# Graph attention layer with batch norm, residual and layer norm

A Trainium2 kernel in Tile, and a series of changes to it. Each change is traced through the code, then its result is given.

The kernel first projects all nodes into a key and value table `kvd` in DRAM, while the first eight groups of edges get their source rows of `x` directly. The main loop then handles groups of up to eight 128-edge tiles: one-hot matrices select the queries and sum the messages on TensorE, VectorE forms products and scores, and ScalarE does `Exp` and most PSUM copies. Work on several groups is staggered within one iteration, and tiles rotate through tagged pools whose slots and tracked accesses order the engines; `tc.manual_schedule()` keeps the written order on each engine. Checks on the destination order set a flag that selects the general path `any_order`. A last loop applies batch norm, the residual and the layer norm and writes `out`.

## The reference

~~~python
import numpy as np
import jax
import jax.numpy as jnp
def _softmax(x, axis=-1):
    return jax.nn.softmax(x, axis=axis)
def _gelu(x):
    return jax.nn.gelu(x, approximate=True)
def _silu(x):
    return jax.nn.silu(x)
def _sigmoid(x):
    return jax.nn.sigmoid(x)
def _layernorm(x, axis=-1, eps=1e-05):
    m = jnp.mean(x, axis=axis, keepdims=True)
    v = jnp.var(x, axis=axis, keepdims=True)
    return (x - m) / jnp.sqrt(v + eps)
def _scatter_add(tgt, idx, src, axis=0):
    return tgt.at[idx].add(src)
def _segment_sum(src, seg, n):
    return jax.ops.segment_sum(src, seg, n)
kernel_name = 'mk_gnn_resnorm_d1_gnn_r8_36cd62'
def setup_inputs(seed: int=0):
    np.random.seed(seed)
    _w = jnp.asarray
    def _rec_inputs():
        import jax
        import jax.numpy as jnp
        _gk = jax.random.key(seed)
        x = -0.000202 + 1 * jax.random.normal(jax.random.fold_in(_gk, 1), (12500, 128), jnp.float32)
        _s = jax.random.randint(jax.random.fold_in(_gk, 2), (100000,), 0, 12500, jnp.int32)
        _d = jax.random.randint(jax.random.fold_in(_gk, 3), (100000,), 0, 12500, jnp.int32)
        _loop = jnp.arange(12500, dtype=jnp.int32)
        src = jnp.concatenate([_s, _d, _loop])
        dst = jnp.concatenate([_d, _s, _loop])
        _o = jnp.argsort(dst, stable=True)
        src = src[_o]
        dst = dst[_o]
        edge_attr_128 = -4.21973e-05 + 0.999841 * jax.random.normal(jax.random.fold_in(_gk, 11), (212500, 128), jnp.float32)
        return (x, src, dst, edge_attr_128)
    x, src, dst, edge_attr_128 = _rec_inputs()
    def _L0_gnn_setup():
        import jax, jax.numpy as jnp
        import numpy as np
        NUM_HEADS = 8
        BN_EPS = 1e-05
        ATTN_EPS = 1e-06
        key = jax.random.key(seed)
        N, E, D = (6250, 75000, 128)
        ks = jax.random.split(key, 7)
        s = 1.0 / np.sqrt(D).astype(np.float32)
        return {'x': jax.random.normal(ks[0], (N, D), jnp.float32), 'edge_attr': jax.random.normal(ks[1], (E, D), jnp.float32), 'WQ': jax.random.normal(ks[2], (D, D), jnp.float32) * s, 'WK': jax.random.normal(ks[3], (D, D), jnp.float32) * s, 'WV': jax.random.normal(ks[4], (D, D), jnp.float32) * s, 'WE': jax.random.normal(ks[5], (D, D), jnp.float32) * s, 'bn_gamma': jnp.ones((D,), jnp.float32), 'bn_beta': jnp.zeros((D,), jnp.float32), 'edge_index': jax.random.randint(ks[6], (2, E), 0, N, dtype=jnp.int32)}
    _L0_gnn_all = _L0_gnn_setup()
    _L0_gnn_in = {k: v for k, v in _L0_gnn_all.items() if k in ('WQ', 'WK', 'WV', 'WE', 'bn_gamma', 'bn_beta')}
    del _L0_gnn_all
    return {'x': x, 'src': src, 'dst': dst, 'edge_attr_128': edge_attr_128, 'L0_gnn_WQ': _L0_gnn_in['WQ'], 'L0_gnn_WK': _L0_gnn_in['WK'], 'L0_gnn_WV': _L0_gnn_in['WV'], 'L0_gnn_WE': _L0_gnn_in['WE'], 'L0_gnn_bn_gamma': _L0_gnn_in['bn_gamma'], 'L0_gnn_bn_beta': _L0_gnn_in['bn_beta']}
def reference(x, src, dst, edge_attr_128, L0_gnn_WQ, L0_gnn_WK, L0_gnn_WV, L0_gnn_WE, L0_gnn_bn_gamma, L0_gnn_bn_beta):
    import jax
    import jax.numpy as jnp
    def _L0_gnn_ref(x, edge_attr, WQ, WK, WV, WE, bn_gamma, bn_beta, edge_index):
        import jax, jax.numpy as jnp
        import numpy as np
        NUM_HEADS = 8
        BN_EPS = 1e-05
        ATTN_EPS = 1e-06
        N, D = x.shape
        H = NUM_HEADS
        dh = D // H
        Q = (x @ WQ).reshape(N, H, dh)
        K = (x @ WK).reshape(N, H, dh)
        V = (x @ WV).reshape(N, H, dh)
        Eh = (edge_attr @ WE).reshape(-1, H, dh)
        src, dst = (edge_index[0], edge_index[1])
        score = K[src] * Q[dst] / jnp.sqrt(jnp.float32(dh)) * Eh
        score = jnp.exp(jnp.clip(score.sum(-1, keepdims=True), -5.0, 5.0))
        msg = V[src] * score
        wV = jax.ops.segment_sum(msg, dst, num_segments=N)
        Z = jax.ops.segment_sum(score, dst, num_segments=N)
        h_attn = (wV / (Z + ATTN_EPS)).reshape(N, D)
        h = x + h_attn
        mean = h.mean(axis=0)
        var = jnp.mean((h - mean) ** 2, axis=0)
        return (h - mean) * jax.lax.rsqrt(var + BN_EPS) * bn_gamma + bn_beta
    edge_index = jnp.stack([src, dst])
    x = _layernorm(x + _L0_gnn_ref(x, edge_attr_128, L0_gnn_WQ, L0_gnn_WK, L0_gnn_WV, L0_gnn_WE, L0_gnn_bn_gamma, L0_gnn_bn_beta, edge_index), axis=-1)
    return x
_drawn_inputs = setup_inputs
def setup_inputs(seed=0):
    import zlib
    import numpy as np
    out = dict(_drawn_inputs(seed))
    spreads = {'L0_gnn_bn_gamma': (1.0, 0.2), 'L0_gnn_bn_beta': (0.0, 0.1)}
    factors = {}
    for name, (base, spread) in spreads.items():
        noise = np.random.default_rng([zlib.crc32(name.encode()), seed]).standard_normal(out[name].shape)
        drawn = base * np.exp(spread * noise) if base else spread * noise
        out[name] = jnp.asarray(drawn.astype(out[name].dtype))
    for name, factor in factors.items():
        out[name] = (out[name] * factor).astype(out[name].dtype)
    return out
~~~

## The kernel

This version passes the check below.

~~~python
from contextlib import ExitStack
import concourse.bass as bass
import concourse.tile as tile
from concourse import mybir
from concourse.bass import ds
from concourse._compat import with_exitstack
F32 = mybir.dt.float32
BF16 = mybir.dt.bfloat16
I32 = mybir.dt.int32
AF = mybir.ActivationFunctionType
OP = mybir.AluOpType
AX = mybir.AxisListType
ET = mybir.EngineType
P = 128
H = 8
DH = 16
W = P + H
G = 8
CH = 500
NSLOT = 8
NX = 8
EARLY = 5
def plan(N, E):
    T = -(-E // P)
    last = [5, 4, 2, 2]
    n, r = divmod(T - sum(last), G)
    assert n > 1
    if r == 1:
        last[0] += 1
    sizes = [G] * n + [r] * (r > 1) + last
    starts = [sum(sizes[:g]) for g in range(len(sizes))]
    NCH = N // CH
    assert N % CH == 0
    due = {}
    thr = [0.0] * len(sizes)
    for j in range(NCH):
        need = (CH * (j + 1) + 64) * E
        g = next((g for g, t in enumerate(starts) if t * P * N >= need), None)
        if g is not None:
            due.setdefault(g, []).append(j)
            thr[g] = float(CH * (j + 1))
    return sizes, starts, NCH, due, thr
@with_exitstack
def gnn_kernel(
    ctx: ExitStack,
    tc: tile.TileContext,
    x: bass.AP,
    xT: bass.AP,
    src: bass.AP,
    dst: bass.AP,
    dstb: bass.AP,
    eaT: bass.AP,
    wq: bass.AP,
    wk: bass.AP,
    wv: bass.AP,
    we: bass.AP,
    gamma: bass.AP,
    beta: bass.AP,
    thr: bass.AP,
    out: bass.AP,
    slow_only: bool = False,
):
    nc = tc.nc
    N, D = out.shape
    T = src.shape[1]
    NG = dstb.shape[1]
    sizes, starts, NCH, due, _ = plan(N, T * P)
    assert D == P and NG == len(sizes)
    ctx.enter_context(tc.manual_schedule())
    consts = ctx.enter_context(tc.tile_pool(name="consts", bufs=1))
    dram = ctx.enter_context(tc.tile_pool(name="dram", bufs=1, space=bass.MemoryType.DRAM))
    rows = ctx.enter_context(tc.tile_pool(name="rows", bufs=1))
    lps = ExitStack()
    wp = lps.enter_context(tc.tile_pool(name="work", bufs=2))
    psp = lps.enter_context(tc.tile_pool(name="psum", bufs=1, space=bass.MemoryType.PSUM))
    kvd = dram.tile([N, 2 * P], F32, name="kvd")
    nxg = min(NX, sum(k == G for k in sizes))
    srcs = consts.tile([P, T], I32, name="srcs")
    nc.scalar.dma_start(srcs[:, :nxg * G], src[:, :nxg * G])
    w_kv = consts.tile([P, 2 * P], F32, name="w_kv")
    nc.sync.dma_start(w_kv[:, :P], wk)
    nc.sync.dma_start(w_kv[:, P:], wv)
    hx = consts.tile([P, N + P], F32, name="hx")
    cut = min(26 * G, sizes.count(G) * G)
    loaded = [0]
    def load_xT(upto):
        while loaded[0] < min(upto, N):
            c = loaded[0]
            n = min(512 if c < 1024 else 1024, N - c)
            nc.sync.dma_start(hx[:, c:c + n], xT[:, c:c + n])
            loaded[0] += n
    load_xT(1024)
    base_i = consts.tile([P, NG], I32, name="base_i")
    rel_i = consts.tile([P, T], I32, name="rel_i")
    rel = rel_i.bitcast(F32)
    thr_s = consts.tile([1, NG], F32, name="thr_s")
    w_q = consts.tile([P, P], F32, name="w_q")
    w_e = consts.tile([P, P], F32, name="w_e")
    gb = consts.tile([P, 2], F32, name="gb")
    def load_rest():
        nc.scalar.dma_start(base_i, bass.AP(tensor=dstb.tensor, offset=dstb.offset, ap=[[0, P], [1, NG]]))
        nc.scalar.dma_start(rel_i[:, :cut], dst[:, :cut])
        nc.scalar.dma_start(w_q, wq)
        nc.scalar.dma_start(w_e, we)
        nc.scalar.dma_start(srcs[:, nxg * G:cut], src[:, nxg * G:cut])
    def load_last():
        nc.scalar.dma_start(rel_i[:, cut:], dst[:, cut:])
        nc.scalar.dma_start(srcs[:, cut:], src[:, cut:])
        nc.scalar.dma_start(gb[:, 0:1], gamma)
        nc.scalar.dma_start(gb[:, 1:2], beta)
        nc.scalar.dma_start(thr_s, thr)
    io_i = consts.tile([P, P], I32, name="io_i")
    nc.gpsimd.iota(io_i, pattern=[[1, P]], base=0, channel_multiplier=0)
    pi_i = consts.tile([P, 1], I32, name="pi_i")
    nc.gpsimd.iota(pi_i, pattern=[[0, 1]], base=0, channel_multiplier=1)
    iota = consts.tile([P, P], F32, name="iota")
    nc.vector.tensor_copy(iota, io_i)
    piota = consts.tile([P, 1], F32, name="piota")
    nc.vector.tensor_copy(piota, pi_i)
    ident = consts.tile([P, P], F32, name="ident")
    nc.vector.tensor_scalar(ident, iota, piota, None, op0=OP.is_equal)
    ident_b = consts.tile([P, P], BF16, name="ident_b")
    nc.vector.tensor_copy(ident_b, ident)
    cent = consts.tile([P, P], F32, name="cent")
    nc.vector.tensor_scalar(cent, ident, -1.0 / P, None, op0=OP.add)
    ones = consts.tile([P, 1], F32, name="ones")
    nc.vector.memset(ones, 1.0)
    eps = consts.tile([P, 1], F32, name="eps")
    nc.vector.memset(eps, 1e-5)
    nc.vector.memset(hx[:, N:], 0.0)
    stats = consts.tile([P, NCH, 6], F32, name="stats")
    KV, XG, SLOT, PAIR = {}, {}, {}, {}
    free = list(range(NSLOT))
    pending = list(range(nxg, NG))
    table = [False]
    def slot(i):
        return rows.tile([P, 2 * G * P], F32, name=f"slot{i}")
    def kv_view(g, t):
        SLOT[g] = t[0]
        v = t[1].rearrange("p (g d) -> p g d", d=2 * P)
        KV[g] = lambda a, b, c, n=P: v[:, a:b, c:c + n]
    def gather(out, table, e):
        nc.gpsimd.indirect_dma_start(out=out, out_offset=None, in_=table,
                                     in_offset=bass.IndirectOffsetOnAxis(ap=srcs[:, e:e + 1], axis=0))
    def load_kv():
        while free and pending and table[0]:
            g = pending.pop(0)
            i = free.pop(0)
            kv_view(g, (i, slot(i)))
            for j in range(sizes[g]):
                gather(KV[g](j, j + 1, 0, 2 * P).rearrange("p a d -> p (a d)"), kvd, starts[g] + j)
    for g in range(nxg):
        if g % 2 == 0:
            PAIR[g // 2] = free.pop(0)
            t = slot(PAIR[g // 2])
        XG[g] = t[:, (g % 2) * G * P:(g % 2 + 1) * G * P].rearrange("p (g d) -> p g d", d=P)
        for j in range(G):
            gather(XG[g][:, j, :], x, g * G + j)
    turn = [0]
    def evac(o, i, act=None):
        turn[0] += 1
        if act or (act is None and turn[0] % 2):
            nc.scalar.activation(o, i, AF.Copy)
        else:
            nc.vector.tensor_copy(o, i)
    def wide():
        t = psp.tile([P, 4, P], F32, name=("ps_e", "ps_q")[turn[0] % 2], bufs=2)
        return t.rearrange("p (a b) d -> p a (b d)", b=2)
    def turned():
        return psp.tile([P, 4, P], F32, name="ps_t", bufs=2)
    XT = {}
    def turn_x(g, a, act=None):
        XT[g, a] = wp.tile([P, 4, P], F32, name="xt", bufs=2)
        ps = turned()
        for j in range(4):
            nc.tensor.transpose(ps[:, j, :], XG[g][:, a + j, :], ident)
        evac(XT[g, a], ps, act)
    def project(g, a, ps_kv, act=None):
        for c in (0, 2):
            ps = ps_kv()
            for j in (0, 1):
                nc.tensor.matmul(ps[:, j, :], XT[g, a][:, c + j, :], w_kv, start=True, stop=True)
            evac(KV[g](a + c, a + c + 2, 0, 2 * P), ps, act)
        if a and (g % 2 or g == nxg - 1):
            free.append(PAIR[g // 2])
            load_kv()
    def within(f, g):
        if 0 <= g < NG:
            f(g)
    runs = []
    for g, k in enumerate(sizes):
        if runs and runs[-1][2] == k and runs[-1][1] - runs[-1][0] < 26:
            runs[-1][1] = g + 1
        else:
            runs.append([g, g + 1, k])
    def vw(a, r):
        return a[:, starts[r[0]]:starts[r[0]] + (r[1] - r[0]) * r[2]].rearrange("p (g k) -> p g k", k=r[2])
    def bc(a, r):
        return a[:, r[0]:r[1], None].to_broadcast([P, r[1] - r[0], r[2]])
    base_f = consts.tile([P, NG], F32, name="base_f")
    lim = consts.tile([P, NG], F32, name="lim")
    keep = consts.tile([P, NG], F32, name="keep")
    carry = consts.tile([P, NG], F32, name="carry")
    def locate():
        nc.vector.tensor_copy(base_f, base_i)
        nc.vector.tensor_sub(lim[:, :NG - 1], base_f[:, 1:], base_f[:, :NG - 1])
        nc.vector.memset(lim[:, NG - 1:], float(P))
        nc.vector.tensor_scalar(keep, lim, piota, None, op0=OP.is_gt)
        nc.vector.tensor_scalar(carry, lim, piota, None, op0=OP.is_equal)
        nc.vector.tensor_scalar(lim, lim, float(P - 1), None, op0=OP.min)
    def place(r):
        nc.vector.tensor_copy(vw(rel, r), vw(rel_i, r))
        nc.vector.tensor_tensor(vw(rel, r), vw(rel, r), bc(base_f, r), op=OP.subtract)
    bad = consts.tile([P, len(runs) + 1], F32, name="bad")
    bad_i = consts.tile([1, 1], I32, name="bad_i")
    def check(i):
        tmp = wp.tile([P, 26, G], F32, name="tmp", bufs=1)
        if i < len(runs):
            r = runs[i]
            v = tmp[:, :r[1] - r[0], :r[2]]
            nc.vector.tensor_tensor(v, vw(rel, r), bc(lim, r), op=OP.is_gt)
            nc.vector.scalar_tensor_tensor(v, vw(rel, r), 0.0, v, op0=OP.is_lt, op1=OP.add,
                                           accum_out=bad[:, i:i + 1])
        elif i == len(runs):
            t = wp.tile([1, NG], F32, name="tmp1", bufs=1)
            nc.vector.memset(bad[:, i:], 0.0)
            nc.vector.tensor_tensor(t, base_f[0:1, :], thr_s, op=OP.is_lt)
            nc.vector.tensor_reduce(bad[0:1, i:], t, axis=AX.X, op=OP.add)
        elif i == len(runs) + 1:
            t = wp.tile([P, 1], F32, name="bad1", bufs=1)
            nc.vector.tensor_reduce(t, bad, axis=AX.X, op=OP.add)
            if slow_only:
                nc.vector.memset(t, 1.0)
            ps = psp.tile([P, P], F32, name="ps_m", bufs=1)
            nc.tensor.matmul(ps[0:1, 0:1], t, ones, start=True, stop=True)
            nc.vector.tensor_copy(bad_i, ps[0:1, 0:1])
    B4 = 4 * P
    NY = -(-N // B4)
    XR = {}
    todo = list(range(NY))
    def width(i):
        return min(B4, N - i * B4)
    def load_x():
        t = slot(free.pop(0))
        for k in range(4):
            if todo:
                i = todo.pop(0)
                XR[i] = t[:, k * B4:(k + 1) * B4]
                nc.sync.dma_start(XR[i][:, :width(i)], xT[:, i * B4:i * B4 + width(i)])
    EA, OH, OT, Q3, XW, BASE, MSG, QE, EH, OS, AT, AGG, OB = ({} for _ in range(13))
    def nt(g):
        return sizes[g]
    def halves(g):
        n = nt(g)
        return [(0, min(4, n))] + ([(4, n)] if n > 4 else [])
    def load(g):
        n = nt(g)
        EA[g] = wp.tile([P, G, P], F32, name="ea", bufs=3)
        nc.sync.dma_start(EA[g][:, :n, :].rearrange("p a b -> p (a b)"),
                          eaT[:, starts[g] * P:(starts[g] + n) * P])
    def project_main(g):
        half = [rows.tile([P, 4, 2 * P], F32, name="t", bufs=4) for _ in range(2)]
        KV[g] = lambda a, b, c, n=P: half[a // 4][:, a % 4:a % 4 + b - a, c:c + n]
        turn_x(g, 0, True)
        turn_x(g, 4, True)
        yield
        for a in (0, 4):
            project(g, a, lambda: turned().rearrange("p (a b) d -> p a (b d)", b=2), True)
            yield
    def q_window(g):
        b = nc.values_load(base_i[0:1, g:g + 1], engines=(ET.Activation,), min_val=0, max_val=N,
                           skip_runtime_bounds_check_because="a node id")
        BASE[g] = b
        XW[g] = wp.tile([P, P], F32, name="xw", bufs=5)
        nc.scalar.activation(XW[g], hx[:, ds(b, P)], AF.Copy)
    def onehot(g):
        n = nt(g)
        OB[g] = wp.tile([P, G, P], BF16, name="ob", bufs=2)
        nc.vector.tensor_tensor(OB[g][:, :n, :], iota[:, None, :].to_broadcast([P, n, P]),
                                rel[:, starts[g]:starts[g] + n, None].to_broadcast([P, n, P]), op=OP.is_equal)
    def transposes(g):
        n = nt(g)
        OT[g] = wp.tile([P, G, P], BF16, name="ot", bufs=2)
        ps = psp.tile([P, G, P], BF16, name="ps_t", bufs=2)
        for j in range(n):
            nc.tensor.transpose(ps[:, j, :], OB[g][:, j, :], ident_b)
        nc.scalar.activation(OT[g][:, :n, :], ps[:, :n, :], AF.Copy)
        OH[g] = wp.tile([P, G, P], F32, name="oh", bufs=3)
        nc.scalar.activation(OH[g][:, :n, :], OB[g][:, :n, :], AF.Copy)
    PQ, QR = {}, {}
    def q_mm(g):
        PQ[g] = psp.tile([P, P], F32, name="ps_m", bufs=1)
        nc.tensor.matmul(PQ[g], XW[g], w_q, start=True, stop=True)
    def q_hi(g):
        Q3[g] = wp.tile([P, 3, P], BF16, name="q3", bufs=2)
        nc.scalar.activation(Q3[g][:, 0, :], PQ[g], AF.Copy, scale=0.25)
    def q_mid(g):
        QR[g] = wp.tile([P, P], F32, name="qr", bufs=2)
        nc.vector.scalar_tensor_tensor(QR[g], PQ[g], 0.25, Q3[g][:, 0, :], op0=OP.mult, op1=OP.subtract)
        nc.scalar.activation(Q3[g][:, 1, :], QR[g], AF.Copy)
    def q_lo(g):
        nc.vector.tensor_sub(Q3[g][:, 2, :], QR[g], Q3[g][:, 1, :])
    def ehqe(g):
        steps = project_main(g) if g < nxg and g not in SLOT else iter(())
        next(steps, None)
        within(q_mm, g + 1)
        QE[g], EH[g] = [], []
        for a, b in halves(g):
            next(steps, None)
            eh = psp.tile([P, 4, P], F32, name="ps_e", bufs=2)
            qe = psp.tile([P, 4, P], F32, name="ps_q", bufs=2)
            for j in range(a, b):
                for k in range(3):
                    nc.tensor.matmul(qe[:, j - a, :], OT[g][:, j, :], Q3[g][:, k, :],
                                     start=(k == 0), stop=(k == 2))
            for j in range(a, b):
                nc.tensor.matmul(eh[:, j - a, :], EA[g][:, j, :], w_e, start=True, stop=True)
            QE[g].append(qe)
            EH[g].append(eh)
    PR, SS, RZ = {}, {}, {}
    def products(g):
        PR[g] = wp.tile([P, G, P], F32, name="p", bufs=1)
        for i, (a, b) in enumerate(halves(g)):
            nc.vector.tensor_tensor(PR[g][:, a:b, :], KV[g](a, b, 0), QE[g][i][:, :b - a, :], op=OP.mult)
        for i, (a, b) in enumerate(halves(g)):
            nc.vector.tensor_tensor(PR[g][:, a:b, :], PR[g][:, a:b, :], EH[g][i][:, :b - a, :], op=OP.mult)
    def scores(g):
        n = nt(g)
        SS[g] = wp.tile([P, G, H], F32, name="s", bufs=2)
        nc.vector.tensor_reduce(SS[g][:, :n, :], PR[g][:, :n, :].rearrange("p t (h d) -> p t h d", d=DH),
                                axis=AX.X, op=OP.add)
    def clip_exp(g):
        n = nt(g)
        nc.vector.tensor_scalar(SS[g][:, :n, :], SS[g][:, :n, :], 5.0, -5.0, op0=OP.min, op1=OP.max)
        MSG[g] = wp.tile([P, G, W], F32, name="msg", bufs=1)
        nc.scalar.activation(MSG[g][:, :n, P:], SS[g][:, :n, :], AF.Exp)
    def message(g):
        for a, b in (halves(g) if g < nxg and g not in SLOT else [(0, sizes[g])]):
            nc.vector.tensor_tensor(
                MSG[g][:, a:b, :P].rearrange("p t (h d) -> p t h d", d=DH),
                KV[g](a, b, P).rearrange("p t (h d) -> p t h d", d=DH),
                MSG[g][:, a:b, P:, None].to_broadcast([P, b - a, H, DH]), op=OP.mult)
        if g in SLOT:
            free.append(SLOT[g])
            load_kv()
    def gather_sum(g):
        n = nt(g)
        AGG[g] = psp.tile([P, W], F32, name="ps_a", bufs=1)
        for j in range(n):
            if g and j == n - 1:
                nc.tensor.matmul(AGG[g][0:1, :], carry[:, g - 1:g], OS[g - 1], start=False, stop=False)
            nc.tensor.matmul(AGG[g], OH[g][:, j, :], MSG[g][:, j, :], start=(j == 0), stop=(j == n - 1))
    def sums_out(g):
        OS[g] = wp.tile([P, W], F32, name="os", bufs=2)
        nc.scalar.activation(OS[g], AGG[g], AF.Copy)
    def denom(g):
        RZ[g] = wp.tile([P, H], F32, name="rz", bufs=2)
        nc.vector.tensor_scalar(RZ[g], OS[g][:, P:], 1e-6, None, op0=OP.add)
    def recip(g):
        nc.vector.reciprocal(RZ[g], RZ[g])
    def attn(g):
        AT[g] = wp.tile([P, P], F32, name="at", bufs=2)
        nc.vector.scalar_tensor_tensor(
            AT[g].rearrange("p (h d) -> p h d", d=DH), OS[g][:, :P].rearrange("p (h d) -> p h d", d=DH),
            keep[:, g:g + 1], RZ[g][:, :, None].to_broadcast([P, H, DH]), op0=OP.mult, op1=OP.mult)
    def add_x(g):
        ps = psp.tile([P, P], F32, name="ps_m", bufs=1)
        nc.tensor.matmul(ps, AT[g], ident, start=True, stop=False)
        nc.tensor.matmul(ps, ident, XW[g], start=False, stop=True)
        nc.scalar.activation(hx[:, ds(BASE[g], P)], ps, AF.Copy)
    def bn_part(j):
        nc.vector.bn_stats(stats[:, j, :], hx[:, j * CH:(j + 1) * CH])
    def start_group(g):
        q_window(g)
        onehot(g)
        transposes(g)
    def split_q(g):
        q_hi(g)
        q_mid(g)
        q_lo(g)
    NB = -(-N // P)
    def table_rows(b):
        t = rows.tile([P, 4, 2 * P], F32, name="t", bufs=4)
        for q in range(b, min(b + 4, NB), 2):
            ps = wide()
            m = min(2, NB - q)
            for i in range(m):
                n = min(P, N - (q + i) * P)
                nc.tensor.matmul(ps[:n, i, :], hx[:, (q + i) * P:(q + i) * P + n], w_kv, start=True, stop=True)
            fl = min(m, N // P - q)
            if fl:
                evac(t[:, q - b:q - b + fl, :], ps[:, :fl, :])
            if fl < m:
                nc.vector.tensor_copy(t[:n, q - b + fl, :], ps[:n, fl, :])
        full = min(4, N // P - b)
        if full > 0:
            nc.sync.dma_start(kvd[b * P:(b + full) * P, :].rearrange("(c p) d -> p c d", p=P), t[:, :full, :])
        if b + 4 > N // P and N % P:
            r0 = N // P * P
            nc.sync.dma_start(kvd[r0:N, :], t[:N - r0, N // P - b, :])
    NQ = -(-NB // 4)
    early = min(EARLY, nxg)
    piece = {}
    for k in range(2 * early):
        piece.setdefault(3 + k * (NQ - 4) // (2 * early), []).append((k // 2, 4 * (k % 2)))
    for q in range(NQ):
        load_xT((q + 5) * 4 * P)
        if q == 2:
            load_rest()
        if q == NQ // 2:
            locate()
            place(runs[0])
        for g, a in piece.get(q, []):
            if a == 0:
                i = free.pop(0)
                kv_view(g, (i, slot(i)))
            turn_x(g, a)
        table_rows(4 * q)
        for g, a in piece.get(q, []):
            project(g, a, wide)
        if q == NQ - 2:
            within(load, 0)
        if q == NQ - 5:
            start_group(0)
            q_mm(0)
            split_q(0)
        if q == NQ - 2:
            start_group(1)
    within(q_window, 2)
    table[0] = True
    load_kv()
    within(load, 1)
    within(load, 2)
    ehqe(0)
    split_q(1)
    load_last()
    done = set()
    first_check, every = NG // 8, max(1, NG // (2 * len(runs) + 4))
    assert first_check + every * (len(runs) + 1) < NG
    for g in range(NG + 1):
        within(load, g + 3)
        within(sums_out, g - 1)
        within(ehqe, g + 1)
        within(q_hi, g + 2)
        within(products, g)
        within(scores, g)
        within(denom, g - 1)
        within(clip_exp, g)
        within(recip, g - 1)
        within(q_mid, g + 2)
        within(attn, g - 1)
        within(q_window, g + 3)
        within(onehot, g + 2)
        within(transposes, g + 2)
        within(q_lo, g + 2)
        within(message, g)
        for r in runs[1:]:
            if g == max(0, r[0] - 10):
                place(r)
        if g >= first_check and (g - first_check) % every == 0:
            check((g - first_check) // every)
        while free and todo and not pending:
            load_x()
        within(add_x, g - 1)
        within(gather_sum, g)
        for j in due.get(g, []):
            bn_part(j)
            done.add(j)
    for j in range(NCH):
        if j not in done:
            bn_part(j)
    lps.close()
    flag = nc.values_load(bad_i[0:1, 0:1], min_val=0, max_val=1 << 20,
                          skip_runtime_bounds_check_because="a count")
    with tc.If(flag != 0):
        any_order(tc, N, T, hx, xT, src, dst, eaT, w_q, w_e, kvd, dram, ident, stats, NCH)
    mv = consts.tile([P, 2], F32, name="mv")
    nc.vector.bn_aggr(mv, stats)
    ab = consts.tile([P, 2], F32, name="ab")
    nc.scalar.activation(ab[:, 0:1], mv[:, 1:2], AF.Sqrt, bias=eps)
    nc.vector.reciprocal(ab[:, 0:1], ab[:, 0:1])
    nc.vector.tensor_mul(ab[:, 0:1], ab[:, 0:1], gb[:, 0:1])
    nc.vector.tensor_mul(ab[:, 1:2], ab[:, 0:1], mv[:, 0:1])
    nc.vector.tensor_sub(ab[:, 1:2], gb[:, 1:2], ab[:, 1:2])
    fin = ctx.enter_context(tc.tile_pool(name="fin", bufs=3))
    fps = ctx.enter_context(tc.tile_pool(name="fps", bufs=8, space=bass.MemoryType.PSUM))
    Y, PY, V = {}, {}, {}
    def blocks(i):
        n = width(i)
        return [(k, min(P, n - k * P)) for k in range(-(-n // P))]
    def normed(i):
        c, n = i * B4, width(i)
        Y[i] = fin.tile([P, B4], F32, name="y", bufs=5)
        nc.vector.tensor_scalar(Y[i][:, :n], hx[:, c:c + n], ab[:, 0:1], ab[:, 1:2], op0=OP.mult, op1=OP.add)
    def residual(i):
        n = width(i)
        eng = nc.vector if i % 12 == 11 or i == NY - 1 else nc.gpsimd
        eng.tensor_tensor(Y[i][:, :n], Y[i][:, :n], XR[i][:, :n], op=OP.add)
    def centred(i):
        PY[i] = fps.tile([P, 4, P], F32, name="ps_y", bufs=8)
        for k, m in blocks(i):
            nc.tensor.matmul(PY[i][:m, k, :], Y[i][:, k * P:k * P + m], cent, start=True, stop=True)
    def variance(i):
        V[i] = fin.tile([P, 4], F32, name="v", bufs=5)
        sq = fin.tile([P, P], F32, name="sq")
        bl = blocks(i)
        if bl[-1][1] < P:
            nc.vector.memset(V[i], 1.0)
        for k, m in bl:
            nc.scalar.activation(sq[:m], PY[i][:m, k, :], AF.Square, accum_out=V[i][:m, k:k + 1])
        nc.scalar.activation(V[i][:, :len(bl)], V[i][:, :len(bl)], AF.Sqrt, bias=eps, scale=1.0 / P)
    def scaled(i):
        c = i * B4
        bl = blocks(i)
        nb, fb = len(bl), sum(m == P for _, m in bl)
        nc.vector.reciprocal(V[i][:, :nb], V[i][:, :nb])
        o = fin.tile([P, 4, P], F32, name="o")
        if fb:
            nc.vector.tensor_tensor(o[:, :fb, :], PY[i][:, :fb, :], V[i][:, :fb, None].to_broadcast([P, fb, P]),
                                    op=OP.mult)
            nc.sync.dma_start(out[c:c + fb * P, :].rearrange("(c p) d -> p c d", p=P), o[:, :fb, :])
        for k, m in bl[fb:]:
            nc.vector.tensor_scalar(o[:m, k, :], PY[i][:m, k, :], V[i][:m, k:k + 1], None, op0=OP.mult)
            nc.sync.dma_start(out[c + k * P:c + k * P + m, :], o[:m, k, :])
    for i in range(NY + 5):
        for f, k in ((normed, i), (residual, i), (centred, i - 1), (variance, i - 2), (scaled, i - 5)):
            if 0 <= k < NY:
                f(k)
def any_order(tc, N, T, hx, xT, src, dst, eaT, w_q, w_e, kvd, dram, ident, stats, NCH):
    nc = tc.nc
    NB = -(-N // P)
    qd = dram.tile([NB * P + P, P], F32, name="qd")
    acc = dram.tile([NB * P + P, W], F32, name="acc")
    with tc.tile_pool(name="ao", bufs=1) as ap, \
            tc.tile_pool(name="ao_ps", bufs=1, space=bass.MemoryType.PSUM) as pp:
        nc.sync.dma_start(hx[:, :N], xT)
        zero = ap.tile([P, W], F32, name="zero")
        nc.vector.memset(zero, 0.0)
        for b in range(NB + 1):
            nc.sync.dma_start(acc[b * P:(b + 1) * P, :], zero)
            qs = ap.tile([P, P], F32, name="qs", bufs=2)
            if b < NB:
                n = min(P, N + P - b * P)
                ps = pp.tile([P, P], F32, name="ps_q", bufs=2)
                nc.tensor.matmul(ps[:n], hx[:, b * P:b * P + n], w_q, start=True, stop=True)
                nc.vector.tensor_copy(qs[:n], ps[:n])
            else:
                nc.vector.memset(qs, 0.0)
            nc.sync.dma_start(qd[b * P:(b + 1) * P, :], qs)
        si = ap.tile([P, 1], I32, name="si")
        di = ap.tile([P, 1], I32, name="di")
        df = ap.tile([P, 1], F32, name="df")
        ea = ap.tile([P, P], F32, name="ea1")
        kv = ap.tile([P, 2 * P], F32, name="kv1")
        qe = ap.tile([P, P], F32, name="qe1")
        ac = ap.tile([P, W], F32, name="ac1")
        sel = ap.tile([P, P], F32, name="sel")
        s = ap.tile([P, H], F32, name="s1")
        msg = ap.tile([P, W], F32, name="msg1")
        with tc.For_i(0, T) as t:
            nc.sync.dma_start(si, src[:, ds(t, 1)])
            nc.sync.dma_start(di, dst[:, ds(t, 1)])
            nc.sync.dma_start(ea, eaT[:, ds(t * P, P)])
            nc.gpsimd.indirect_dma_start(out=kv, out_offset=None, in_=kvd,
                                         in_offset=bass.IndirectOffsetOnAxis(ap=si[:, :1], axis=0))
            nc.gpsimd.indirect_dma_start(out=qe, out_offset=None, in_=qd,
                                         in_offset=bass.IndirectOffsetOnAxis(ap=di[:, :1], axis=0))
            nc.gpsimd.indirect_dma_start(out=ac, out_offset=None, in_=acc,
                                         in_offset=bass.IndirectOffsetOnAxis(ap=di[:, :1], axis=0))
            nc.vector.tensor_copy(df, di)
            dt = pp.tile([P, P], F32, name="ps_d")
            nc.tensor.transpose(dt, df.to_broadcast([P, P]), ident)
            nc.vector.tensor_scalar(sel, dt, df, None, op0=OP.is_equal)
            eh = pp.tile([P, P], F32, name="ps_e1")
            nc.tensor.matmul(eh, ea, w_e, start=True, stop=True)
            nc.vector.scalar_tensor_tensor(qe, qe, 0.25, kv[:, :P], op0=OP.mult, op1=OP.mult)
            nc.vector.tensor_tensor(qe, qe, eh, op=OP.mult)
            nc.vector.tensor_reduce(s, qe.rearrange("p (h d) -> p h d", d=DH), axis=AX.X, op=OP.add)
            nc.vector.tensor_scalar(s, s, 5.0, -5.0, op0=OP.min, op1=OP.max)
            nc.scalar.activation(msg[:, P:], s, AF.Exp)
            nc.vector.tensor_tensor(
                msg[:, :P].rearrange("p (h d) -> p h d", d=DH), kv[:, P:].rearrange("p (h d) -> p h d", d=DH),
                msg[:, P:, None].to_broadcast([P, H, DH]), op=OP.mult)
            sm = pp.tile([P, W], F32, name="ps_s")
            nc.tensor.matmul(sm, sel, msg, start=True, stop=True)
            nc.vector.tensor_add(ac, ac, sm)
            nc.gpsimd.indirect_dma_start(out=acc, out_offset=bass.IndirectOffsetOnAxis(ap=di[:, :1], axis=0),
                                         in_=ac, in_offset=None)
        for b in range(NB):
            n = min(P, N - b * P)
            a = ap.tile([P, W], F32, name="a", bufs=2)
            nc.sync.dma_start(a, acc[b * P:(b + 1) * P, :])
            r = ap.tile([P, H], F32, name="r", bufs=2)
            nc.vector.tensor_scalar(r, a[:, P:], 1e-6, None, op0=OP.add)
            nc.vector.reciprocal(r, r)
            at = ap.tile([P, P], F32, name="at1", bufs=2)
            nc.vector.tensor_tensor(
                at.rearrange("p (h d) -> p h d", d=DH), a[:, :P].rearrange("p (h d) -> p h d", d=DH),
                r[:, :, None].to_broadcast([P, H, DH]), op=OP.mult)
            ps = pp.tile([P, P], F32, name="ps_q", bufs=2)
            nc.tensor.transpose(ps, at, ident)
            nc.vector.tensor_add(hx[:, b * P:b * P + n], hx[:, b * P:b * P + n], ps[:, :n])
        for j in range(NCH):
            nc.vector.bn_stats(stats[:, j, :], hx[:, j * CH:(j + 1) * CH])
def lay_out(x, src, dst, edge_attr_128, L0_gnn_WQ, L0_gnn_WK, L0_gnn_WV, L0_gnn_WE, L0_gnn_bn_gamma,
            L0_gnn_bn_beta):
    import numpy as np
    x, src, dst, ea = (np.asarray(a) for a in (x, src, dst, edge_attr_128))
    N, E = x.shape[0], src.shape[0]
    sizes, starts, _, _, thr = plan(N, E)
    T = sum(sizes)
    def tiles(a, fill):
        p = np.full((T * P,), fill, np.int32)
        p[:E] = a
        return np.ascontiguousarray(p.reshape(T, P).T)
    eaT = np.zeros((P, T * P), np.float32)
    eaT[:, :E] = ea.T
    return {
        "x": np.ascontiguousarray(x),
        "xT": np.ascontiguousarray(x.T),
        "src": tiles(src, 0),
        "dst": tiles(dst, N),
        "dstb": np.ascontiguousarray(dst[None, [t * P for t in starts]]),
        "eaT": eaT,
        "wq": np.asarray(L0_gnn_WQ), "wk": np.asarray(L0_gnn_WK),
        "wv": np.asarray(L0_gnn_WV), "we": np.asarray(L0_gnn_WE),
        "gamma": np.asarray(L0_gnn_bn_gamma).reshape(P, 1),
        "beta": np.asarray(L0_gnn_bn_beta).reshape(P, 1),
        "thr": np.asarray([thr], np.float32),
    }
def kernel(**inputs):
    import numpy as np
    import concourse.bacc as bacc
    from concourse.bass_utils import run_bass_kernel_spmd
    N = np.asarray(inputs["x"]).shape[0]
    arrays = lay_out(**inputs)
    nc = bacc.Bacc("TRN2", target_bir_lowering=False, num_devices=1)
    args = [nc.dram_tensor(k, a.shape, mybir.dt.from_np(a.dtype), kind="ExternalInput").ap()
            for k, a in arrays.items()]
    args.append(nc.dram_tensor("out", (N, P), F32, kind="ExternalOutput").ap())
    with tile.TileContext(nc) as tc:
        gnn_kernel(tc, *args)
    r = run_bass_kernel_spmd(nc, [arrays], core_ids=[0])
    return r.results[0]["out"]
~~~

## The check

Each version is built for the chip and then run in the instruction-level simulator with its race detector on. The run must end, and the outputs must be finite and agree with the reference within bounds. A version can fail by a data race (a PSUM bank conflict among them), a semaphore race, a deadlock, NaN or inf, wrong values, a read of memory that it has not written, or a refusal by the build. The simulator fills memory that was never written with NaN and refuses most reads of bytes that still belong to an earlier tile. Tile gives a tile its slot at its first write; tiles of one tag take their slots in the order in which the code first writes them, while other ready work may be reordered; a deadlock over slots is found when the kernel is built.

## Change 1, to the kernel above

~~~diff
--- before.py
+++ after.py
@@ -420,12 +420,18 @@
             project(g, a, wide)
         if q == NQ - 2:
             within(load, 0)
-        if q == NQ - 5:
-            start_group(0)
-            q_mm(0)
-            split_q(0)
-        if q == NQ - 2:
-            start_group(1)
+        if q in (NQ - 5, NQ - 2):
+            g = int(q == NQ - 2)
+            q_window(g)
+            onehot(g)
+            transposes(g)
+            if g == 0:
+                q_mm(g)
+            else:
+                within(ehqe, 0)
+            q_hi(g)
+            q_mid(g)
+            q_lo(g)
     within(q_window, 2)
     table[0] = True
     load_kv()
~~~

The calls to `start_group` and `split_q` in the table loop are written out, and at `q == NQ - 2` `q_mm(1)` is reached through an added `ehqe(0)`, while the later `ehqe(0)` and `split_q(1)` stay. Two things are to be checked: whether the repeated `Q3[1]`, `PQ[1]`, `QE[0]` and `EH[0]` tiles all obtain slots, and whether `EA[0]`, `OT[0]` and `Q3[0]` are written before the earlier `ehqe(0)`.

`PQ` uses `ps_m` with one buffer and `Q3` uses `q3` with two. The first `PQ[1]` is read only by `q_hi(1)` and `q_mid(1)`, and the first `Q3[1]` only by `q_mid(1)` and `q_lo(1)`, all inside the table loop. Their slots are free for the repeats, which compute the same values from the same `XW[1]`.

The first `ehqe(0)` fills both `ps_e` and both `ps_q` buffers. The later `ehqe(0)` rebinds `QE[0]` and `EH[0]`, so `products(0)` reads only the second set and nothing reads the first. Each of those tiles is released after its own matmuls, which leaves room for the single `wide()` tile of `table_rows(96)` and then for the second set.

With N = 12500, `NQ` is 25. `place(runs[0])` runs at q = 12, and at q = 20 the `g == 0` pass writes `OT[0]` and three planes of `Q3[0]`. At q = 23 `within(load, 0)` stands above the branch, so `EA[0]` is written before the earlier `ehqe(0)`. All three operands are written before they are read.

Verdict: it passes the check.

Result: the version passed the check.

## Change 2, to the kernel above

~~~diff
--- before.py
+++ after.py
@@ -275,18 +275,16 @@
         nc.scalar.activation(XW[g], hx[:, ds(b, P)], AF.Copy)
     def onehot(g):
         n = nt(g)
-        OB[g] = wp.tile([P, G, P], BF16, name="ob", bufs=2)
-        nc.vector.tensor_tensor(OB[g][:, :n, :], iota[:, None, :].to_broadcast([P, n, P]),
+        OH[g] = wp.tile([P, G, P], F32, name="oh", bufs=3)
+        nc.vector.tensor_tensor(OH[g][:, :n, :], iota[:, None, :].to_broadcast([P, n, P]),
                                 rel[:, starts[g]:starts[g] + n, None].to_broadcast([P, n, P]), op=OP.is_equal)
     def transposes(g):
-        n = nt(g)
         OT[g] = wp.tile([P, G, P], BF16, name="ot", bufs=2)
-        ps = psp.tile([P, G, P], BF16, name="ps_t", bufs=2)
-        for j in range(n):
-            nc.tensor.transpose(ps[:, j, :], OB[g][:, j, :], ident_b)
-        nc.scalar.activation(OT[g][:, :n, :], ps[:, :n, :], AF.Copy)
-        OH[g] = wp.tile([P, G, P], F32, name="oh", bufs=3)
-        nc.scalar.activation(OH[g][:, :n, :], OB[g][:, :n, :], AF.Copy)
+        for a, b in halves(g):
+            ps = psp.tile([P, 4, P], F32, name="ps_t", bufs=2)
+            for j in range(a, b):
+                nc.tensor.transpose(ps[:, j - a, :], OH[g][:, j, :], ident)
+            nc.scalar.activation(OT[g][:, a:b, :], ps[:, :b - a, :], AF.Copy)
     PQ, QR = {}, {}
     def q_mm(g):
         PQ[g] = psp.tile([P, P], F32, name="ps_m", bufs=1)
~~~

The one-hot matrix is built directly in F32 as `OH`, and `transposes` turns it in F32 through one `ps_t` tile per half, dropping the BF16 `OB`. Two things are to be checked: whether `onehot(g + 2)` finds an `oh` slot among three while earlier groups still await `gather_sum`, and whether each F32 `ps_t` half fits one bank and fills every `OT` column that `ehqe` reads.

In iteration g the code calls `onehot(g + 2)` before `gather_sum(g)`. `OH[g]` and `OH[g + 1]` still have readers there, and the new tile makes three, which is `bufs=3`. The slot comes from `OH[g - 1]`, whose last reader `gather_sum(g - 1)` stands in the previous iteration. That matmul needs `message(g - 1)`, which VectorE meets before `onehot(g + 2)`, so VectorE never waits on work behind itself. The first three, `OH[0]`, `OH[1]` and `OH[2]`, find empty slots.

A `ps_t` tile of `[P, 4, P]` in F32 holds 4 × 128 × 4 = 2048 bytes per partition, the size of one bank by the Trainium skill's PSUM page. `halves` gives (0, 4) and (4, 8) for eight tiles, (0, 4) and (4, 5) for five, and one piece for four or two. Each piece is copied to `OT[g][:, a:b, :]`, so columns 0 to n - 1 are all filled, the ones `ehqe` reads. The entries are 0 and 1, exact in BF16. The `ps_t` tiles of `transposes` are emptied by ScalarE copies in the same order.

Verdict: it passes the check.

Result: the version passed the check.

## Change 3, on top of change 1

~~~diff
--- before.py
+++ after.py
@@ -409,7 +409,6 @@
             load_rest()
         if q == NQ // 2:
             locate()
-            place(runs[0])
         for g, a in piece.get(q, []):
             if a == 0:
                 i = free.pop(0)
@@ -418,17 +417,14 @@
         table_rows(4 * q)
         for g, a in piece.get(q, []):
             project(g, a, wide)
-        if q == NQ - 2:
-            within(load, 0)
+        if q >= NQ - 6 and q - NQ + 6 < 3:
+            within(load, q - NQ + 6)
         if q in (NQ - 5, NQ - 2):
             g = int(q == NQ - 2)
             q_window(g)
             onehot(g)
             transposes(g)
-            if g == 0:
-                q_mm(g)
-            else:
-                within(ehqe, 0)
+            q_mm(g)
             q_hi(g)
             q_mid(g)
             q_lo(g)
~~~

The `place(runs[0])` call is removed, `load` of the first three groups is issued from the table loop, and `q_mm(g)` replaces the branch that called `ehqe(0)`. Two things are to be checked: whether the `runs[0]` columns of `rel` hold rebased floats when `onehot(0)` reads them, and whether the remaining `load(1)` and `load(2)` obtain `ea` slots while `EA[0]` awaits `ehqe(0)`.

`rel` is `rel_i.bitcast(F32)`, the same bytes under another type. `locate` fills `base_f`, `lim`, `keep` and `carry` but does not touch `rel`, and the main loop calls `place(r)` only for `runs[1:]`. `runs[0]` is groups 0 to 25, columns 0 to 207, so those columns keep raw int32 node ids.

Read as F32, an id d is d × 2^-149, far below 1, so it equals none of the `iota` values 1 to 127. `onehot` therefore marks no column from 1 to 127, and a node at such an offset in its group loses its edges from `OH` and `OT`. Queries and message sums come out wrong for most of the first 208 × 128 = 26624 of 212500 edges, which have the lowest destinations. `check(0)` does not catch this: these patterns are neither below 0.0 nor above `lim`, so the flag stays zero and `any_order` is not entered.

The loads at q = 19, 20 and 21 fill the three `ea` slots. The repeated `load(1)` and `load(2)` replace tiles that nothing reads, so two slots come free while `EA[0]` waits for `ehqe(0)`. That place holds; the lower nodes receive wrong attention.

Verdict: it gives wrong values.

Result: the version gave wrong values.

~~~text
output 0 (12500, 128): relative error 6.628e-02 (under 2e-2 is asked for); farthest at (1104, 67): -1.9328545331954956 for -0.2736121118068695
~~~
